# A change to a kernel

A Trainium2 kernel in raw Bass. Each change is traced through the code before it is run; then its result is given, and at the end why.

## The inputs

From the reference program:

~~~python
kernel_name = 'mk_recurrent_d1_jaxref_r4_b219f5'
_drawn_inputs = setup_inputs
def setup_inputs(seed: int=0):
    np.random.seed(seed)
    _w = jnp.asarray
    def _L0_attn_setup():
        import jax, jax.numpy as jnp
        import numpy as np
        BASE_THETA = 0.5
        K_DOP = 0.2
        K_NOR = 0.15
        K_SERO = 0.1
        DIM = 256
        key = jax.random.key(seed)
        ks = jax.random.split(key, 9)
        scale = 1.0 / np.sqrt(DIM)
        x = jax.random.normal(ks[0], (2, 512, DIM), dtype=jnp.float32)
        Wq = jax.random.normal(ks[1], (DIM, DIM), dtype=jnp.float32) * scale
        bq = jnp.zeros((DIM,), dtype=jnp.float32)
        Wk = jax.random.normal(ks[2], (DIM, DIM), dtype=jnp.float32) * scale
        bk = jnp.zeros((DIM,), dtype=jnp.float32)
        Wv = jax.random.normal(ks[3], (DIM, DIM), dtype=jnp.float32) * scale
        bv = jnp.zeros((DIM,), dtype=jnp.float32)
        Wo = jax.random.normal(ks[4], (DIM, DIM), dtype=jnp.float32) * scale
        bo = jnp.zeros((DIM,), dtype=jnp.float32)
        return {'x': x, 'Wq': Wq, 'bq': bq, 'Wk': Wk, 'bk': bk, 'Wv': Wv, 'bv': bv, 'Wo': Wo, 'bo': bo}
    _L0_attn_in = _L0_attn_setup()
    def _L0_ffn_setup():
        import jax, jax.numpy as jnp
        import numpy as np
        TOP_K = 2
        key = jax.random.key(seed)
        k1, k2, k3 = jax.random.split(key, 3)
        B, S, H, E = (4, 512, 256, 8)
        x = jax.random.normal(k1, (B, S, H), dtype=jnp.float32)
        gate_w = jax.random.normal(k2, (E, H), dtype=jnp.float32) / np.sqrt(H)
        gate_b = jnp.zeros((E,), dtype=jnp.float32)
        expert_w = jax.random.normal(k3, (E, H, H), dtype=jnp.float32) / np.sqrt(H)
        expert_b = jnp.zeros((E, H), dtype=jnp.float32)
        return {'x': x, 'gate_w': gate_w, 'gate_b': gate_b, 'expert_w': expert_w, 'expert_b': expert_b}
    _L0_ffn_in = _L0_ffn_setup()
    _d = {'L0_attn_x': _L0_attn_in['x'], 'L0_attn_Wq': _L0_attn_in['Wq'], 'L0_attn_bq': _L0_attn_in['bq'], 'L0_attn_Wk': _L0_attn_in['Wk'], 'L0_attn_bk': _L0_attn_in['bk'], 'L0_attn_Wv': _L0_attn_in['Wv'], 'L0_attn_bv': _L0_attn_in['bv'], 'L0_attn_Wo': _L0_attn_in['Wo'], 'L0_attn_bo': _L0_attn_in['bo'], 'L0_ffn_gate_w': _L0_ffn_in['gate_w'], 'L0_ffn_gate_b': _L0_ffn_in['gate_b'], 'L0_ffn_expert_w': _L0_ffn_in['expert_w'], 'L0_ffn_expert_b': _L0_ffn_in['expert_b']}
    _x0 = _d['L0_attn_x']
    _d['L0_attn_x'] = jax.random.normal(jax.random.fold_in(jax.random.key(seed), 1), (1, 4096, 256), dtype=_x0.dtype)
    del _x0
    return _d
def setup_inputs(seed=0):
    import zlib
    import numpy as np
    out = dict(_drawn_inputs(seed))
    spreads = {'L0_attn_bq': (0.0, 0.8),
     'L0_attn_bk': (0.0, 0.8),
     'L0_attn_bv': (0.0, 0.342),
     'L0_attn_bo': (0.0, 0.342),
     'L0_ffn_gate_b': (0.0, 0.8),
     'L0_ffn_expert_b': (0.0, 0.8)}
    factors = {}
    for name, (base, spread) in spreads.items():
        noise = np.random.default_rng([zlib.crc32(name.encode()), seed]).standard_normal(out[name].shape)
        drawn = base * np.exp(spread * noise) if base else spread * noise
        out[name] = jnp.asarray(drawn.astype(out[name].dtype))
    for name, factor in factors.items():
        out[name] = (out[name] * factor).astype(out[name].dtype)
    return out
~~~

## The kernel

This version passes the check below. Parts that the changes do not touch are left out, as marked.

~~~python
from contextlib import ExitStack
import concourse.bass as bass
from concourse import mybir
F32 = mybir.dt.float32
F32R = mybir.dt.float32r
I32 = mybir.dt.int32
U32 = mybir.dt.uint32
ALU = mybir.AluOpType
ACT = mybir.ActivationFunctionType
AX = mybir.AxisListType
P = 128
S = 4096
D = 256
KD = D // P
E = 8
NT = S // P
GT = 2
NG = NT // GT
GW = GT * P
BANK = 512
VG = D + E
EPS = 1e-5
RSQRT_MAGIC = float(0x5F3759DF)
BATCHES = (2, 3, 5, 6)
BEND = [sum(BATCHES[:n + 1]) for n in range(len(BATCHES))]
BT = max(BATCHES) * GT
UT = 2
UR = UT * P
NU = 2 * S // UR + E - 1
XBUF = 3
REGION = S + UR
SPARE = E - 1
XROWS = E * REGION + SPARE * UR
XPARTS = (4, 12, 16)
XEND = [sum(XPARTS[:n + 1]) for n in range(len(XPARTS))]
NB = S // GW
KPC = 4
CPB = NT // KPC
NS = NB * CPB
RING = 12
EXP_LAG = 10
SHIFT_LAG = 9
PV_LAG = 12
PBUF = 2
VW = D + 2
EARLY = 7
UNITS = (0, 0, 0, 0, 0, 20, 19)
def after(engine, semaphore, count):
    if count > 0:
        engine.wait_ge(semaphore, count)
class Steps:
    def __init__(self, engine, semaphore):
        self.engine, self.semaphore, self.n = engine, semaphore, 0
    def count(self, instruction):
        self.n += 1
        instruction.then_inc(self.semaphore, 1)
    def wait(self):
        self.engine.wait_ge(self.semaphore, self.n)
    def wait_for(self, instruction):
        self.count(instruction)
        self.wait()
def passes(hi, lo, moving_hi, moving_lo):
    return ((hi, moving_hi), (hi, moving_lo), (lo, moving_hi))
def build(nc, x, wq, wk, wv, wo_t, small, gate_0, expert_rows, expert_0, bo, out):
    xs_dram = nc.dram_tensor("expert_rows_scratch", [XROWS, D], F32).ap()
    ys_dram = nc.dram_tensor("expert_out_scratch", [NU * UR, D], F32).ap()
    xt_dram = nc.dram_tensor("xn_t_scratch", [NG, 2, P, KD, GW], F32).ap()
    x2, out2 = x[0], out[0]
    ctx = ExitStack()
    with ctx:
        def sb(name, shape, dt=F32, where=ctx, side="left"):
            return where.enter_context(nc.sbuf_tensor(name, shape, dt, side=side))
        def ps(name, shape, where):
            return where.enter_context(nc.psum_tensor(name, shape, F32))
        def sem(name):
            return ctx.enter_context(nc.semaphore(name))
        ident = sb("ident", [P, P])
        k_hi = sb("k_hi", [P, KD, S], F32R)
        k_lo = sb("k_lo", [P, KD, S], F32R)
        with ExitStack() as shared:
            wq_f = sb("wq_f", [P, KD, D], F32, shared)
            wk_f = sb("wk_f", [P, KD, D], F32, shared)
        xq = [(sb("xq_hi0", [P, KD, GW], F32R), sb("xq_lo0", [P, KD, GW], F32R))]
        slot = sb("slot", [P, NT, 2], U32)
        y_row = sb("y_row", [P, NT, 2], U32)
        weight = sb("weight", [P, NT, 2])
        k_ready, k_hi_done, k_lo_done, v_lo = map(sem, ("k_ready", "k_hi_done", "k_lo_done", "v_lo"))
        st_stored = [sem(f"st_stored{f}") for f in range(NG)]
        scattered = [sem(f"scattered{b}") for b in range(len(BATCHES))]
        ones_set, counted, weighted, slots_done = map(sem, ("ones_set", "counted", "weighted", "slots_done"))
        ffn = ExitStack()
        ew_hi = sb("ew_hi", [P, KD, E * D], F32R, ffn, "right")
        with ExitStack() as shared:
            ew = sb("ew", [P, KD, E * D], F32, shared, "right")
        ew_lo = sb("ew_lo", [P, KD, E * D], F32R, ffn, "right")
        idx = sb("idx", [P, NU], F32, ffn, "right")
        count = sb("count", [P, E], F32, ffn, "right")
        ends = sb("ends", [1, E], I32, ffn, "right")
        skip = sb("skip", [P, E], F32, ffn, "right")
        zeros = sb("zeros", [P, P], F32, ffn, "right")
        table = sb("table", [1, 2, NU], I32, ffn, "right")
        ew_low, padded = sem("ew_low"), sem("padded")
        phase12 = ExitStack()
        x_all = sb("x_all", [P, NT, D], F32, phase12, "right")
        a_hi = sb("a_hi", [P, KD, D], F32R, phase12, "right")
        a_lo = sb("a_lo", [P, KD, D], F32R, phase12, "right")
        vg_hi = sb("vg_hi", [P, KD, VG], F32R, phase12, "right")
        vg_lo = sb("vg_lo", [P, KD, VG], F32R, phase12, "right")
        ew0 = sb("ew0", [P, E * D], F32, phase12, "right")
        tri = sb("tri", [P, P], F32, phase12, "right")
        ones = sb("ones", [P, P], F32, phase12, "right")
        not0 = sb("not0", [P, 1], F32, phase12, "right")
        stats = sb("stats", [P, NT, 6], F32, phase12, "right")
        total = sb("total", [P, NT], F32, phase12, "right")
        spread = sb("spread", [P, NT], F32, phase12, "right")
        var = sb("var", [P, NT], F32, phase12, "right")
        newton = sb("newton", [P, NT], F32, phase12, "right")
        rstd = sb("rstd", [P, NT], F32, phase12, "right")
        shift = sb("shift", [P, NT], F32, phase12, "right")
        rev = sb("rev", [P, 1, E], F32, phase12, "right")
        logits = sb("logits", [P, NT, E], F32, phase12, "right")
        top1 = sb("top1", [P, BT, 1], F32, phase12, "right")
        top2 = sb("top2", [P, BT, 1], F32, phase12, "right")
        rank1 = sb("rank1", [P, BT, 1], F32, phase12, "right")
        rank2 = sb("rank2", [P, BT, 1], F32, phase12, "right")
        equal = sb("equal", [P, BT, E], F32, phase12, "right")
        rest = sb("rest", [P, BT, E], F32, phase12, "right")
# ... lines 128 to 132 left out
        before = sb("before", [P, 1, E], F32, phase12, "right")
        gexp = sb("gexp", [P, BT, E + 1], F32, phase12, "right")
        gsum = sb("gsum", [P, BT, 1], F32, phase12, "right")
        ginv = sb("ginv", [P, BT, 1], F32, phase12, "right")
        ps_x = ps("ps_x", [P, 2, KD, GW], phase12)
        ps_r = ps("ps_r", [P, BANK], phase12)
        ps_a = ps("ps_a", [P, KD, D], phase12)
        EW_PARTS = [(k, slice(h, h + E * D // 2)) for k in (1, 0) for h in (0, E * D // 2)]
# ... lines 141 to 149 left out
        def group(a, f):
            return a[:, :, f * GW:(f + 1) * GW]
        def xn_transposes(pe, f):
            pe.wait_ge(xn_ready, f + 1)
            after(pe, xt_lo, f - 1)
            for t in range(GT):
                for k in range(KD):
                    tr = nc.tensor.transpose(ps_x[:, f % 2, k, t * P:(t + 1) * P],
                                             x_all[:, f * GT + t, k * P:(k + 1) * P], ident[:])
            tr.then_inc(xt_ready, 1)
        def normalise(act, f):
            part = next(n for n, end in enumerate(XEND) if f * GT < end)
            act.wait_ge(ln_done[part], 1)
            for t in range(GT):
                tile = f * GT + t
                last = nc.scalar.activation(x_all[:, tile, 1:], x_all[:, tile, 1:], ACT.Identity,
                                            scale=rstd[:, tile:tile + 1], bias=shift[:, tile:tile + 1])
            last.then_inc(xn_ready, 1)
        def xn_high(act, f):
            act.wait_ge(xt_ready, f + 1)
            nc.scalar.copy(group(k_hi, f), ps_x[:, f % 2]).then_inc(xt_hi, 1)
        def xn_low(dve, f):
            dve.wait_ge(xt_hi, f + 1)
            nc.vector.tensor_tensor(group(k_lo, f), ps_x[:, f % 2], group(k_hi, f).bitcast(F32), ALU.subtract
                                    ).then_inc(xt_lo, 1)
        def statistics(dve, tiles):
            for tile in tiles:
                part = next(n for n, end in enumerate(XEND) if tile < end)
                dve.wait_ge(x_part[part], 16)
                nc.vector.bn_stats(stats[:, tile, :], x_all[:, tile, :]).then_inc(stats_done, 1)
        def layer_norm_terms(engine, unit, step, part, beside=None):
            tiles = slice(XEND[part] - XPARTS[part], XEND[part])
# ... lines 182 to 202 left out
        with nc.Block() as block:
            with ExitStack() as ph:
# ... lines 205 to 219 left out
                def load_x(engine, n):
                    tiles = slice(XEND[n] - XPARTS[n], XEND[n])
                    engine.dma_start(x_all[:, tiles, :], x2[tiles.start * P:tiles.stop * P, :].rearrange("(t p) d -> p t d", p=P)
                                     ).then_inc(x_part[n], 16)
                def rows(a):
                    return a.rearrange("(k p) n -> p k n", p=P)
                def less_first(unit, full, raw, col):
                    for k in range(KD):
                        unit.tensor_scalar(full[:, k, 1:], raw[:, k, 1:], raw[:, k, 0:1], None, ALU.subtract)
                    return unit.tensor_copy(full[:, :, 0:1], small_sb[:, :, E + col:E + col + 1])
                @block.sync
                def _(sp):
                    load_x(sp, 0)
                    sp.dma_start(wv_sb[:], rows(wv)).then_inc(v_in, 16)
                    sp.dma_start(wo_sb[:], rows(wo_t)).then_inc(o_in, 16)
                    load_x(sp, 1)
                    load_x(sp, 2)
                    sp.dma_start(wq_sb[:], rows(wq)).then_inc(qk_in, 16)
                    sp.dma_start(wk_sb[:], rows(wk)).then_inc(qk_in, 16)
                    sp.dma_start(ew0[:], expert_0.partition_broadcast(P)).then_inc(ew0_in, 16)
                    for k in (1, 0):
                        sp.dma_start(ew[:, k, :], expert_rows[k * P:(k + 1) * P, :]).then_inc(ew_in[k], 16)
                @block.gpsimd
                def _(pool):
                    nc.gpsimd.memset(ident[:], 0.0).then_inc(pool_const, 1)
                    nc.gpsimd.iota(idx_i[:], [[1, NU]], base=0, channel_multiplier=0).then_inc(pool_const, 1)
                    nc.gpsimd.memset(ones[:], 1.0).then_inc(pool_const, 1)
                    nc.gpsimd.memset(tri[:], 1.0).then_inc(pool_const, 1)
                    pool.wait_ge(pool_const, 4)
                    nc.gpsimd.affine_select(out=ident[:], in_=ident[:], compare_op=ALU.not_equal, fill=1.0, base=0,
                                            pattern=[[-1, P]], channel_multiplier=1).then_inc(pool_const, 1)
                    nc.gpsimd.affine_select(out=tri[:], in_=tri[:], compare_op=ALU.is_gt, fill=0.0, base=0,
                                            pattern=[[1, P]], channel_multiplier=-1).then_inc(pool_const, 1)
                    layer_norm_terms(pool, nc.gpsimd, Steps(pool, ln_steps[1]), 1)
# ... lines 254 to 268 left out
                def _(act):
                    act.dma_start(small_sb[:], small).then_inc(small_in, 16)
                    act.dma_start(gw0[:], gate_0.partition_broadcast(P)).then_inc(gate_in, 16)
                    act.dma_start(bo_sb[:], bo).then_inc(o_in, 16)
                    normalise(act, 0)
                    xn_high(act, 0)
                    normalise(act, 1)
                    act.wait_ge(v_product, 1)
                    nc.scalar.copy(vg_hi[:, :, 0:D], ps_b[:]).then_inc(v_high, 1)
                @block.vector
                def _(dve):
# ... lines 280 to 292 left out
                    def fold_values():
                        dve.wait_ge(v_in, 16)
                        dve.wait_ge(small_in, 16)
                        less_first(nc.vector, wv_f, wv_sb, 2).then_inc(v_folded, 1)
# ... lines 297 to 316 left out
            A_STEP = 11
            ENDS_STEP = NG + 3
            def load_queries(sp, j):
                after(sp, scores, CPB * (j - 1))
                for n, part in enumerate(xq[j % 2]):
                    sp.dma_start(part[:].bitcast(F32), xt_dram[j, n]).then_inc(xq_loaded[j % 2], 16)
            def ps_k(g):
                return ps_v[:, g // 2 % 2, g % 2].rearrange("p (k n) -> p k n", k=KD)
            @block.sync
            def _(sp):
                def pad(first_row):
                    sp.dma_start(xs_dram[first_row, :].rearrange("(p t) d -> p (t d)", t=UT).rearrange("p (c n) -> p c n", n=P),
                                 zeros[:].rearrange("p (o n) -> p o n", o=1).broadcast_to([P, UT * D // P, P])
                                 ).then_inc(padded, 16)
# ... lines 331 to 344 left out
            def _(pool):
                layer_norm_terms(pool, nc.gpsimd, Steps(pool, ln_steps[2]), 2)
                for b, end in enumerate(BEND):
# ... lines 348 to 358 left out
                    for tile in range((end - BATCHES[b]) * GT, end * GT):
                        for n in range(2):
                            pool.indirect_dma_start(xs_dram[:, :], bass.IndirectOffsetOnAxis(slot[:, tile, n:n + 1], 0),
                                                    x_all[:, tile, :], None).then_inc(scattered[b], 16)
            @block.tensor
            def _(pe):
# ... lines 365 to 387 left out
                def ranks(b):
                    n = BATCHES[b] * GT
                    pe.wait_ge(both_done, b + 1)
                    after(pe, cum_done, b)
                    out = ps_r[:, 0:BT * E].rearrange("p (t e) -> p t e", e=E)
                    nc.tensor.matmul(out[:, 0:n], ones[:], before[:].broadcast_to([P, n, E]), start=True, stop=False)
                    for back in range(1, n):
                        nc.tensor.matmul(out[:, 0:n], ones[:], both[:, BT - back:BT - back + n], start=False, stop=False)
                    nc.tensor.matmul(out[:, 0:n], tri[:], both[:, BT:BT + n], start=False, stop=True).then_inc(rank_ready, 1)
# ... lines 397 to 425 left out
            def _(act):
                def split_v(f):
                    act.wait_ge(vg_ready, f + 1)
                    nc.scalar.copy(vals[:, f * GT:(f + 1) * GT, 0:D], ps_v[:, f % 2, :, 0:D])
                    nc.scalar.copy(logits[:, f * GT:(f + 1) * GT, :], ps_v[:, f % 2, :, D:VG]).then_inc(v_hi, 1)
                def split_k(g):
                    act.wait_ge(k_ready, g + 1)
                    act.wait_ge(st_stored[g], 32)
                    nc.scalar.copy(group(k_hi, g), ps_k(g)).then_inc(k_hi_done, 1)
                def expert_high(n):
                    k, half = EW_PARTS[n]
                    act.wait_ge(ew_diff, n + 1)
                    nc.scalar.copy(ew_hi[:, k, half], ew[:, k, half]).then_inc(ew_high, 1)
                def gate_exp(b):
                    n = BATCHES[b] * GT
                    act.wait_ge(diff_ready, b + 1)
                    nc.scalar.activation(gexp[:, 0:n], gexp[:, 0:n], ACT.Exp).then_inc(gexp_ready, 1)
# ... lines 443 to 450 left out
                for f in range(2, 2 * NG):
# ... lines 452 to 457 left out
                    if f == A_STEP + 1:
                        act.wait_ge(a_product, 1)
                        nc.scalar.copy(a_hi[:], ps_a[:]).then_inc(a_high, 1)
                    if f < NG:
                        split_v(f)
# ... lines 463 to 469 left out
            def _(dve):
                gate = Steps(dve, gate_steps)
                def split_v(f):
                    dve.wait_ge(v_hi, f + 1)
                    nc.vector.tensor_tensor(vals[:, f * GT:(f + 1) * GT, VW:VW + D], ps_v[:, f % 2, :, 0:D],
                                            vals[:, f * GT:(f + 1) * GT, 0:D].bitcast(F32), ALU.subtract
                                            ).then_inc(v_lo, 1)
                def split_k(g):
                    dve.wait_ge(k_hi_done, g + 1)
                    nc.vector.tensor_tensor(group(k_lo, g), ps_k(g), group(k_hi, g).bitcast(F32), ALU.subtract
                                            ).then_inc(k_lo_done, 1)
                def expert_diff(n):
                    k, half = EW_PARTS[n]
                    dve.wait_ge(ew0_in, 16)
                    dve.wait_ge(ew_in[k], 16)
                    nc.vector.scalar_tensor_tensor(ew[:, k, half], ew0[:, half], not0[:] if k == 0 else -1.0, ew[:, k, half],
                                                   ALU.mult, ALU.add).then_inc(ew_diff, 1)
                def expert_low(n):
                    k, half = EW_PARTS[n]
                    dve.wait_ge(ew_high, n + 1)
                    nc.vector.tensor_tensor(ew_lo[:, k, half], ew[:, k, half], ew_hi[:, k, half].bitcast(F32),
                                            ALU.subtract).then_inc(ew_low, 1)
                def batch(b):
                    n = BATCHES[b] * GT
                    return n, slice(BEND[b] * GT - n, BEND[b] * GT)
                def pick_first(b):
                    n, tiles = batch(b)
                    dve.wait_ge(v_hi, BEND[b])
                    after(dve, diff_ready, b)
                    gate.wait_for(nc.vector.tensor_reduce(top1[:, 0:n], logits[:, tiles], AX.X, ALU.max))
# ... lines 500 to 532 left out
                def logit_diffs(b):
                    n, tiles = batch(b)
                    after(dve, weighted, b)
                    nc.vector.tensor_tensor(gexp[:, 0:n, E:], top2[:, 0:n], top1[:, 0:n], ALU.subtract)
                    nc.vector.tensor_tensor(gexp[:, 0:n, 0:E], logits[:, tiles], top1[:, 0:n].broadcast_to([P, n, E]),
                                            ALU.subtract).then_inc(diff_ready, 1)
                def gate_weights(b):
                    n, tiles = batch(b)
                    dve.wait_ge(gexp_ready, b + 1)
                    gate.wait_for(nc.vector.tensor_reduce(gsum[:, 0:n], gexp[:, 0:n, 0:E], AX.X, ALU.add))
                    gate.wait_for(nc.vector.reciprocal(ginv[:, 0:n], gsum[:, 0:n]))
                    nc.vector.tensor_scalar(weight[:, tiles, 0:1], ginv[:, 0:n], 0.5, None, ALU.mult)
                    nc.vector.scalar_tensor_tensor(weight[:, tiles, 1:2], gexp[:, 0:n, E:], 0.5, ginv[:, 0:n],
                                                   ALU.mult, ALU.mult).then_inc(weighted, 1)
# ... lines 547 to 557 left out
                for f in range(2, 2 * NG):
                    if f + 2 < NG:
                        xn_low(dve, f + 2)
                    if f in BEND[1:]:
                        pick_first(BEND.index(f))
                        pick_second(BEND.index(f))
                    if f - 1 in BEND[1:]:
                        slots(BEND.index(f - 1))
                    if f < NG:
                        split_v(f)
                    else:
                        split_k(f - NG)
                    if f - 1 in BEND[1:]:
                        logit_diffs(BEND.index(f - 1))
                    if f == A_STEP + 1:
                        dve.wait_ge(a_high, 1)
                        nc.vector.tensor_tensor(a_lo[:], ps_a[:], a_hi[:].bitcast(F32), ALU.subtract).then_inc(a_low, 1)
                    if f - 3 in BEND:
                        gate_weights(BEND.index(f - 3))
                    if f - NG - 1 in range(len(EW_PARTS)):
                        expert_diff(f - NG - 1)
                    if f - NG - 4 in range(len(EW_PARTS)):
                        expert_low(f - NG - 4)
                    if f == ENDS_STEP + 1:
                        dve.wait_ge(rank_ready, len(BATCHES) + 1)
                        nc.vector.tensor_copy(ends[:], ps_r[0:1, 0:E])
                        nc.vector.scalar_tensor_tensor(count[:], idx[:, 0:E], -float(REGION), ps_r[:, 0:E], ALU.mult, ALU.add
                                                       ).then_inc(counted, 1)
            phase12.close()
            att = ExitStack()
            th = sb("th", [P, KPC, GW], F32, att)
            zmax = sb("zmax", [P, KPC, GW], F32, att)
            ring = [sb(f"ring{n}", [P, KPC, GW], F32, att) for n in range(EARLY)]
            ps_s = ps("ps_s", [P, 2, KPC, GW], att)
            xr = sb("xr", [P, XBUF, UT, D], F32, ffn, "right")
            xt2_hi = sb("xt2_hi", [P, 2, KD, UR], F32R, ffn, "right")
            xt2_lo = sb("xt2_lo", [P, 2, KD, UR], F32R, ffn, "right")
            y_sb = sb("y_sb", [P, 2, UT, D], F32, ffn, "right")
            ffn_ps = ExitStack()
            ps_t = ps("ps_t", [P, 2, KD, UR], ffn_ps)
            ps_y = ps("ps_y", [P, 2, UT, D], ffn_ps)
            th_done, a_done, c_done, tz_done, b_done = map(sem, ("th_done", "a_done", "c_done", "tz_done", "b_done"))
            table_steps, table_ready = sem("table_steps"), sem("table_ready")
            xr_loaded = [sem(f"xr_loaded{n}") for n in range(XBUF)]
            y_stored = [sem("y_stored0"), sem("y_stored1")]
            t_ready, t_hi, t_lo, y_ready, y_out = map(sem, ("t_ready", "t_hi", "t_lo", "y_ready", "y_out"))
            TABLE_STEP = 2
            UEND = [sum(UNITS[:n + 1]) for n in range(EARLY)]
            def units(s):
                return range(UEND[s] - UNITS[s], UEND[s])
            third = ps_y[:].rearrange("p a t d -> p (a t) d")
            UNITS_FROM = next(s for s in range(EARLY) if UNITS[s])
            assert UNITS_FROM == 5
            def chunk_ps(s):
                return third if s in (1, 4) else ps_s[:, {2: 1, 3: 0}.get(s, s % 2)]
            def score(s):
                j, c = s // CPB, s % CPB
                for kt in range(KPC):
                    key = slice((c * KPC + kt) * P, (c * KPC + kt + 1) * P)
                    n = 0
                    for k in range(KD):
                        for left, right in passes(k_hi[:, k, key], k_lo[:, k, key],
                                                  xq[j % 2][0][:, k, :], xq[j % 2][1][:, k, :]):
                            mm = nc.tensor.matmul(chunk_ps(s)[:, kt, :], left, right, start=n == 0, stop=n == 3 * KD - 1)
                            n += 1
                mm.then_inc(scores, 1)
            def tanh_half(act, s):
                act.wait_ge(scores, s + 1)
                after(act, a_done, s)
                nc.scalar.activation(th[:], chunk_ps(s), ACT.Tanh, scale=0.5).then_inc(th_done, 1)
            def tanh_full(act, s):
                act.wait_ge(a_done, s + 1)
                nc.scalar.activation(chunk_ps(s), chunk_ps(s), ACT.Tanh).then_inc(tz_done, 1)
            def running_max(dve, s):
                dve.wait_ge(th_done, s + 1)
                if s % CPB == 0:
                    nc.vector.tensor_scalar(zmax[:], chunk_ps(s), 0.0, None, ALU.max).then_inc(c_done, 1)
                else:
                    dve.wait_ge(c_done, s)
                    nc.vector.scalar_tensor_tensor(zmax[:], chunk_ps(s), 0.0, zmax[:], ALU.max, ALU.max).then_inc(c_done, 1)
            def add_relu(s):
                nc.vector.scalar_tensor_tensor(ring[s % RING][:], chunk_ps(s), 0.0, th[:], ALU.max, ALU.add).then_inc(a_done, 1)
            def theta(dve, s):
                dve.wait_ge(tz_done, s + 1)
                er = ring[s % RING]
                nc.vector.scalar_tensor_tensor(er[:], chunk_ps(s), 1.5, er[:], ALU.mult, ALU.add).then_inc(b_done, 1)
            @block.sync
            def _(sp):
                def load_unit(u):
                    after(sp, t_ready, u - XBUF + 1)
                    row = sp.value_load(table[0:1, 0, u:u + 1], min_val=0, max_val=XROWS - UR)
                    sp.dma_start(xr[:, u % XBUF].rearrange("p t d -> p (t d)"),
                                 xs_dram[bass.ds(row, UR), :].rearrange("(p t) d -> p (t d)", t=UT)
                                 ).then_inc(xr_loaded[u % XBUF], 16)
                for f in range(NG):
                    sp.wait_ge(st_stored[f], 32)
# ... lines 654 to 661 left out
            def _(pe):
                def transposes(u):
                    pe.wait_ge(xr_loaded[u % XBUF], 16 * (u // XBUF + 1))
                    after(pe, t_lo, u - 1)
                    for t in range(UT):
                        for k in range(KD):
                            tr = nc.tensor.transpose(ps_t[:, u % 2, k, t * P:(t + 1) * P],
                                                     xr[:, u % XBUF, t, k * P:(k + 1) * P], ident[:])
                    tr.then_inc(t_ready, 1)
                def experts(u, col):
                    pe.wait_ge(t_lo, u + 1)
                    after(pe, y_out, u - 1)
                    for t in range(UT):
                        n = 0
                        for k in range(KD):
                            hi, lo = (a[:, u % 2, k, t * P:(t + 1) * P] for a in (xt2_hi, xt2_lo))
                            for left, right in passes(hi, lo, *(w[:, k, bass.ds(col, D)] for w in (ew_hi, ew_lo))):
                                mm = nc.tensor.matmul(ps_y[:, u % 2, t, :], left, right, start=n == 0, stop=n == 3 * KD - 1)
                                n += 1
                    mm.then_inc(y_ready, 1)
# ... lines 682 to 684 left out
                pe.wait_ge(counted, 1)
                for s in range(EARLY):
                    after(pe, b_done, {2: 0, 3: 1, 4: 2, 5: 3, 6: 4}.get(s, 0))
                    score(s)
                    for u in units(s):
                        if u == 0:
                            pe.wait_ge(table_ready, 1)
                            transposes(0)
                            pe.wait_ge(b_done, UNITS_FROM)
                        col = pe.value_load(table[0:1, 1, u:u + 1], min_val=0, max_val=(E - 1) * D)
                        if u + 1 < NU:
                            transposes(u + 1)
                        experts(u, col)
            @block.scalar
            def _(act):
                def split(u):
                    act.wait_ge(t_ready, u + 1)
                    after(act, y_ready, u - 1)
                    nc.scalar.copy(xt2_hi[:, u % 2], ps_t[:, u % 2]).then_inc(t_hi, 1)
                def evict(u):
                    act.wait_ge(y_ready, u + 1)
                    after(act, y_stored[u % 2], 16 * (u // 2))
                    nc.scalar.copy(y_sb[:, u % 2], ps_y[:, u % 2]).then_inc(y_out, 1)
                def store_unit(u):
                    act.wait_ge(y_out, u + 1)
                    act.dma_start(ys_dram[u * UR:(u + 1) * UR, :].rearrange("(p t) d -> p t d", t=UT), y_sb[:, u % 2]
                                  ).then_inc(y_stored[u % 2], 16)
                act.wait_ge(weighted, len(BATCHES))
                for s in range(EARLY):
                    if s < UNITS_FROM:
                        tanh_half(act, s)
                    if 1 <= s <= UNITS_FROM:
                        tanh_full(act, s - 1)
                    for n, u in enumerate(units(s)):
                        if u == 0:
                            split(0)
                        if u + 1 < NU:
                            split(u + 1)
                        if n == 0:
                            tanh_half(act, s)
                        if n == 2:
                            tanh_full(act, s)
                        if u > 0:
                            evict(u - 1)
                            store_unit(u - 1)
                evict(NU - 1)
                store_unit(NU - 1)
            @block.vector
            def _(dve):
                step = Steps(dve, table_steps)
                def low(u):
                    dve.wait_ge(t_hi, u + 1)
                    nc.vector.tensor_tensor(xt2_lo[:, u % 2], ps_t[:, u % 2], xt2_hi[:, u % 2].bitcast(F32), ALU.subtract
                                            ).then_inc(t_lo, 1)
                room, room2 = (ring[n][:].rearrange("p k q -> p (k q)") for n in (TABLE_STEP + 1, EARLY - 1))
                tiles, last, bound = room[:, 896:904], room[:, 904:912], room[:, 920:936]
                most = S // UR
                def across(a, n, m):
                    return a.rearrange("p (n o) -> p n o", o=1).broadcast_to([P, n, m])
                def down(a, n, m):
                    return a.rearrange("p (o m) -> p o m", o=1).broadcast_to([P, n, m])
                def unit_table():
                    passed = room[:, 0:NU * E].rearrange("p (i e) -> p i e", e=E)
                    full = room[:, 512:640].rearrange("p (e m) -> p e m", e=E)
                    upto = room[:, 640:704].rearrange("p (e f) -> p e f", e=E)
                    expert, row = room[:, 704:704 + NU], room[:, 768:768 + NU]
                    dve.wait_ge(counted, 1)
                    nc.vector.tensor_tensor(upto, across(idx[:, 0:E], E, E), down(idx[:, 0:E], E, E), ALU.is_ge)
                    step.wait_for(nc.vector.tensor_scalar(bound, idx[:, 0:most], float(UR), None, ALU.mult))
                    step.wait_for(nc.vector.tensor_tensor(full, across(count[:], E, most), down(bound, E, most), ALU.is_gt))
                    step.wait_for(nc.vector.tensor_reduce(tiles, full, AX.X, ALU.add))
                    nc.vector.tensor_scalar(skip[:], tiles, -float(UR), float(REGION), ALU.mult, ALU.add)
                    step.wait_for(nc.vector.tensor_tensor(upto, upto, down(tiles, E, E), ALU.mult))
                    step.wait_for(nc.vector.tensor_reduce(last, upto, AX.X, ALU.add))
                    step.wait_for(nc.vector.tensor_tensor(passed, across(idx[:], NU, E), down(last, NU, E), ALU.is_ge))
                    step.wait_for(nc.vector.tensor_reduce(expert, passed, AX.X, ALU.add))
                    nc.vector.tensor_scalar(expert, expert, float(E - 1), float(D), ALU.min, ALU.mult)
                    step.wait_for(nc.vector.tensor_tensor(passed, passed, down(skip[:], NU, E), ALU.mult))
                    step.wait_for(nc.vector.tensor_reduce(row, passed, AX.X, ALU.add))
                    step.wait_for(nc.vector.scalar_tensor_tensor(row, idx[:], float(UR), row, ALU.mult, ALU.add))
                    nc.vector.tensor_copy(table[:, 0, :], row[0:1])
                    nc.vector.tensor_copy(table[:, 1, :], expert[0:1]).then_inc(table_ready, 1)
                    dve.wait_ge(table_ready, 1)
                def result_rows():
                    pairs = NT * 2
                    passed = room2[:, 0:pairs * E].rearrange("p (i e) -> p i e", e=E)
                    row, skipped, region = room2[:, 512:576], room2[:, 576:640], room2[:, 640:648]
                    nc.vector.tensor_copy(row, slot[:].rearrange("p t n -> p (t n)"))
                    step.wait_for(nc.vector.tensor_scalar(region, idx[:, 0:E], float(REGION), float(REGION), ALU.mult, ALU.add))
                    step.wait_for(nc.vector.tensor_tensor(passed, across(row, pairs, E), down(region, pairs, E), ALU.is_ge))
                    step.wait_for(nc.vector.tensor_tensor(passed, passed, down(skip[:], pairs, E), ALU.mult))
                    step.wait_for(nc.vector.tensor_reduce(skipped, passed, AX.X, ALU.add))
                    step.wait_for(nc.vector.tensor_tensor(y_row[:].rearrange("p t n -> p (t n)"), row, skipped, ALU.subtract))
                def rows_gone(b):
                    dve.wait_ge(scattered[b], 16 * 2 * GT * BATCHES[b])
                for s in range(EARLY):
                    if 3 <= s:
                        rows_gone(min(s - 3, 2))
                    if s < UNITS_FROM:
                        running_max(dve, s)
                        add_relu(s)
                    if 1 <= s <= UNITS_FROM:
                        theta(dve, s - 1)
                    if s == TABLE_STEP:
                        rows_gone(0)
                        unit_table()
                    for n, u in enumerate(units(s)):
                        if u == 6:
                            rows_gone(2)
                            result_rows()
                        if u == 0:
                            low(0)
                        if u + 1 < NU:
                            low(u + 1)
                        if n == 0:
                            running_max(dve, s)
                        if n == 1:
                            add_relu(s)
                        if n == 3:
                            theta(dve, s)
            ffn_ps.close()
            ffn.close()
            with ExitStack() as ph:
                yg = sb("yg", [P, GT, 2, D], F32, ph)
                x_in3 = sb("x_in3", [P, 2, D], F32, ph)
                xq.append((sb("xq_hi1", [P, KD, GW], F32R, ph), sb("xq_lo1", [P, KD, GW], F32R, ph)))
                top_z = sb("top_z", [P, 2, 1, GW], F32, ph)
                p_hi = sb("p_hi", [P, PBUF, KPC, GW], F32R, ph)
                p_lo = sb("p_lo", [P, PBUF, KPC, GW], F32R, ph)
                zfold = sb("zfold", [P, GW], F32, ph)
                row_max = sb("row_max", [P, 2, 1], F32, ph)
                rinv = sb("rinv", [P, 2, 1], F32, ph)
                ring += [sb(f"ring{n}", [P, KPC, GW], F32, ph) for n in range(EARLY, RING)]
                ps_m = ps("ps_m", [P, 2, GW], ph)
                ps_w = ps("ps_w", [P, 2, D], ph)
                ps_o = ps("ps_o", [P, 2, BANK], ph)
                x_loaded, out_stored = [sem("x_loaded0"), sem("x_loaded1")], [sem("out_stored0"), sem("out_stored1")]
                yg_loaded = [sem("yg_loaded0"), sem("yg_loaded1")]
                folded, zt_ready, max_done, top_ready, top_done = map(sem, ("folded", "zt_ready", "max_done", "top_ready", "top_done"))
                d_done, exp_done, p_hi_done, p_lo_done, pv_done = map(sem, ("d_done", "exp_done", "p_hi_done", "p_lo_done", "pv_done"))
                d_last, p_lo_last = sem("d_last"), sem("p_lo_last")
                y1_done, mix_done, tanh_done, g_done = map(sem, ("y1_done", "mix_done", "tanh_done", "g_done"))
                rinv_done, gated, att_done = map(sem, ("rinv_done", "gated", "att_done"))
                LAST = NS - CPB
                LOW_LAST = LAST - 2
                last_o = ps_s[:, 0].rearrange("p k n -> p (k n)").rearrange("p (q n) -> p q n", q=GT)
                q_done = sem("q_done")
                def gather_step(j, q, n):
                    return CPB * j + PV_LAG + GT * q + n
                def scale_step(j, q):
                    return CPB * j + PV_LAG + 3 + q
                @block.sync
                def _(sp):
                    def load_x_rows(i):
                        par = i % 2
                        after(sp, out_stored[par], 16 * (i // 2))
                        sp.dma_start(x_in3[:, par], x2[i * P:(i + 1) * P, :]).then_inc(x_loaded[par], 16)
                    def store_out(i):
                        par = i % 2
                        sp.wait_ge(att_done, i + 1)
                        sp.dma_start(out2[i * P:(i + 1) * P, :], x_in3[:, par]).then_inc(out_stored[par], 16)
                    for par in range(2):
                        sp.wait_ge(y_stored[par], 16 * ((NU + 1 - par) // 2))
                    sp.wait_ge(y_out, NU)
                    load_queries(sp, 1)
                    sp.wait_ge(scores, EARLY + 1)
                    load_x_rows(0)
                    load_x_rows(1)
                    for j in range(NB):
                        if j + 2 < NB:
                            load_queries(sp, j + 2)
                        if j >= 1:
                            for i in (2 * j - 2, 2 * j - 1):
                                store_out(i)
                                load_x_rows(i + 2)
                    for i in (NT - 2, NT - 1):
                        store_out(i)
                    for par in range(2):
                        sp.wait_ge(out_stored[par], 16 * NT // 2)
                @block.tensor
                def _(pe):
                    def weigh(s):
                        j, c, buf = s // CPB, s % CPB, s % PBUF
# ... lines 868 to 873 left out
                        for q in range(GT):
# ... lines 875 to 877 left out
                            row = slice(q * P, (q + 1) * P)
                            for kt in range(KPC):
                                v = vals[:, c * KPC + kt, :]
                                hi, lo = p_hi[:, buf, kt, row], p_lo[:, buf, kt, row]
                                begin, end = c == 0 and kt == 0, c == CPB - 1 and kt == KPC - 1
                                nc.tensor.matmul(o[:, 0:VW], hi, v[:, 0:VW], start=begin, stop=False, skip_group_check=True)
                                nc.tensor.matmul(o[:, 0:D], hi, v[:, VW:VW + D], start=False, stop=False, skip_group_check=True)
                                mm = nc.tensor.matmul(o[:, 0:VW], lo, v[:, 0:VW], start=False, stop=end, skip_group_check=True)
                            if s == NS - 1:
                                mm.then_inc(q_done, 1)
                        if s < NS - 1:
                            mm.then_inc(pv_done, 1)
                    def maxima(j):
                        pe.wait_ge(folded, j)
                        for q in range(GT):
                            mm = nc.tensor.transpose(ps_m[:, 0, q * P:(q + 1) * P], zfold[:, q * P:(q + 1) * P], ident[:])
                        mm.then_inc(zt_ready, 1)
                    pe.wait_ge(ones_set, 1)
                    for s in range(EARLY, NS + PV_LAG):
                        j, c = s // CPB, s % CPB
                        if s < NS:
# ... lines 899 to 915 left out
                def _(act):
                    def weigh_first(j, q):
                        i = GT * j + q
                        act.wait_ge(yg_loaded[q], 32 * (j + 1))
                        after(act, g_done, i)
                        nc.scalar.activation(ps_w[:, 0], yg[:, q, 0], ACT.Identity, scale=weight[:, i, 0:1]).then_inc(y1_done, 1)
                    def shift_rows(j):
                        act.wait_ge(top_ready, j)
                        after(act, d_done, CPB * (j - 2))
                        nc.scalar.copy(top_z[:, (j - 1) % 2, 0, :], ps_m[:, 1, :]).then_inc(top_done, 1)
                    def gate_tanh(i):
                        act.wait_ge(mix_done, i + 1)
                        nc.scalar.activation(ps_w[:, 1], yg[:, i % GT, 1], ACT.Tanh).then_inc(tanh_done, 1)
                    for s in range(EARLY, NS + PV_LAG):
# ... lines 930 to 935 left out
                        if 0 <= e < NS:
# ... lines 937 to 945 left out
                            after(act, pv_done, e - PBUF + 1)
                            nc.scalar.copy(p_hi[:, e % PBUF], er[:]).then_inc(p_hi_done, 1)
                        if s < NS:
                            tanh_full(act, s)
# ... lines 950 to 955 left out
                def _(dve):
                    def mix(i):
                        dve.wait_ge(y1_done, i + 1)
                        g = yg[:, i % GT, 1]
                        nc.vector.scalar_tensor_tensor(g, g, weight[:, i, 1:2], ps_w[:, 0], ALU.mult, ALU.add).then_inc(mix_done, 1)
                    def gate(i):
                        dve.wait_ge(tanh_done, i + 1)
                        g = yg[:, i % GT, 1]
                        nc.vector.scalar_tensor_tensor(g, ps_w[:, 1], 1.0, g, ALU.add, ALU.mult).then_inc(g_done, 1)
# ... lines 965 to 987 left out
                    def shift_last(d):
                        dve.wait_ge(top_done, NB)
                        dve.wait_ge(b_done, d + 1)
                        nc.vector.tensor_tensor(ring[d % RING][:], ring[d % RING][:],
                                                top_z[:, (NB - 1) % 2].broadcast_to([P, KPC, GW]), ALU.subtract
                                                ).then_inc(d_last, 1)
                    def low_last(e):
                        dve.wait_ge(p_hi_done, e + 1)
                        dve.wait_ge(pv_done, e - PBUF + 1)
                        nc.vector.tensor_tensor(p_lo[:, e % PBUF], ring[e % RING][:], p_hi[:, e % PBUF].bitcast(F32), ALU.subtract
                                                ).then_inc(p_lo_last, 1)
                    for s in range(EARLY, NS + PV_LAG):
                        j, c = s // CPB, s % CPB
                        for q in range(GT):
                            if (s - scale_step(0, q) - 1) % CPB == 0 and s > scale_step(0, q):
                                mix(GT * ((s - scale_step(0, q) - 1) // CPB) + q)
                        if c == 0 and j <= NB:
                            dve.wait_ge(zt_ready, j)
                            nc.vector.tensor_reduce(row_max[:], ps_m[:, 0].rearrange("p (q n) -> p q n", q=GT), AX.X, ALU.max
                                                    ).then_inc(max_done, 1)
                        if LAST <= s - SHIFT_LAG < NS:
                            shift_last(s - SHIFT_LAG)
                        if LOW_LAST <= s - EXP_LAG < NS:
                            low_last(s - EXP_LAG)
                        if s < NS:
                            running_max(dve, s)
                            after(dve, p_lo_done, s - RING + 1)
                            add_relu(s)
                            if c == CPB - 1:
                                dve.wait_ge(c_done, s + 1)
                                after(dve, zt_ready, j)
                                nc.vector.tensor_reduce(zfold[:], zmax[:].rearrange("p k q -> p q k"), AX.X, ALU.max
                                                        ).then_inc(folded, 1)
                        for q in range(GT):
                            if (s - scale_step(0, q) - 1) % CPB == 0 and s > scale_step(0, q):
                                gate(GT * ((s - scale_step(0, q) - 1) // CPB) + q)
                        if s >= PV_LAG and (s - PV_LAG) % CPB == CPB - 1:
                            if s - PV_LAG < NS - 1:
                                outputs((s - PV_LAG) // CPB)
                            else:
                                last_outputs()
                        if s < NS:
                            theta(dve, s)
                @block.gpsimd
                def _(pool):
                    def gather(j, q, n):
                        i = GT * j + q
                        if j == 0:
                            for par in range(2):
                                pool.wait_ge(y_stored[par], 16 * ((NU + 1 - par) // 2))
                        after(pool, att_done, GT * (j - 1) + q + 1)
                        pool.indirect_dma_start(yg[:, q, n, :], None, ys_dram[:, :],
                                                bass.IndirectOffsetOnAxis(y_row[:, i, n:n + 1], 0)).then_inc(yg_loaded[q], 16)
                    for s in range(EARLY, NS + PV_LAG):
                        d, e = s - SHIFT_LAG, s - EXP_LAG
                        if 0 <= d < LAST:
                            pool.wait_ge(top_done, d // CPB + 1)
                            pool.wait_ge(b_done, d + 1)
                            nc.gpsimd.tensor_tensor(ring[d % RING][:], ring[d % RING][:],
                                                    top_z[:, d // CPB % 2].broadcast_to([P, KPC, GW]), ALU.subtract
                                                    ).then_inc(d_done, 1)
                        if 0 <= e < LOW_LAST:
                            pool.wait_ge(p_hi_done, e + 1)
                            after(pool, pv_done, e - PBUF + 1)
                            nc.gpsimd.tensor_tensor(p_lo[:, e % PBUF], ring[e % RING][:], p_hi[:, e % PBUF].bitcast(F32), ALU.subtract
                                                    ).then_inc(p_lo_done, 1)
                        for q in range(GT):
# ... lines 1055 to 1060 left out
def kernel(**inputs):
# ... lines 1062 to 1064 left out
    def given(name):
        return np.asarray(inputs[name])
# ... lines 1067 to 1084 left out
    for name, a in arrays.items():
        a = np.ascontiguousarray(a)
        feeds[f"in_{name}"] = a
        args.append(nc.dram_tensor(f"in_{name}", a.shape, mybir.dt.from_np(a.dtype), kind="ExternalInput").ap())
    out = nc.dram_tensor("out_y", [1, S, D], F32, kind="ExternalOutput").ap()
# ... lines 1090 to 1093 left out
~~~

## The check

Each version is built for the chip and then run in the instruction-level simulator with its race detector on. The run must end, and the outputs must be finite and agree with the reference within bounds. A version can fail by a data race, a semaphore race, a deadlock, NaN or inf, wrong values, a read of memory that it has not written, or a refusal by the build. The simulator fills memory that was never written with NaN and refuses most reads of bytes that still belong to an earlier tile.

## Change 1, to the kernel above

~~~diff
--- before.py
+++ after.py
@@ -89,6 +89,13 @@
         scattered = [sem(f"scattered{b}") for b in range(len(BATCHES))]
         ones_set, counted, weighted, slots_done = map(sem, ("ones_set", "counted", "weighted", "slots_done"))
         ffn = ExitStack()
+        with ExitStack() as shared:
+            ew0 = sb("ew0", [P, E * D], F32, shared, "right")
+        with ExitStack() as shared:
+            xr = sb("xr", [P, XBUF, UT, D], F32, shared, "right")
+            y_sb0 = sb("y_sb0", [P, UT, D], F32, shared, "right")
+        xq.append((sb("xq_hi1", [P, KD, GW], F32R, ctx, "right"), sb("xq_lo1", [P, KD, GW], F32R, ctx, "right")))
+        sb("behind_queries", [P, E * D - 2 * KD * GW], F32, ffn, "right")
         ew_hi = sb("ew_hi", [P, KD, E * D], F32R, ffn, "right")
         with ExitStack() as shared:
             ew = sb("ew", [P, KD, E * D], F32, shared, "right")
@@ -106,7 +113,6 @@
         a_lo = sb("a_lo", [P, KD, D], F32R, phase12, "right")
         vg_hi = sb("vg_hi", [P, KD, VG], F32R, phase12, "right")
         vg_lo = sb("vg_lo", [P, KD, VG], F32R, phase12, "right")
-        ew0 = sb("ew0", [P, E * D], F32, phase12, "right")
         tri = sb("tri", [P, P], F32, phase12, "right")
         ones = sb("ones", [P, P], F32, phase12, "right")
         not0 = sb("not0", [P, 1], F32, phase12, "right")
@@ -589,10 +595,9 @@
             zmax = sb("zmax", [P, KPC, GW], F32, att)
             ring = [sb(f"ring{n}", [P, KPC, GW], F32, att) for n in range(EARLY)]
             ps_s = ps("ps_s", [P, 2, KPC, GW], att)
-            xr = sb("xr", [P, XBUF, UT, D], F32, ffn, "right")
             xt2_hi = sb("xt2_hi", [P, 2, KD, UR], F32R, ffn, "right")
             xt2_lo = sb("xt2_lo", [P, 2, KD, UR], F32R, ffn, "right")
-            y_sb = sb("y_sb", [P, 2, UT, D], F32, ffn, "right")
+            y_sb = [y_sb0, sb("y_sb1", [P, UT, D], F32, ffn, "right")]
             ffn_ps = ExitStack()
             ps_t = ps("ps_t", [P, 2, KD, UR], ffn_ps)
             ps_y = ps("ps_y", [P, 2, UT, D], ffn_ps)
@@ -704,10 +709,10 @@
                 def evict(u):
                     act.wait_ge(y_ready, u + 1)
                     after(act, y_stored[u % 2], 16 * (u // 2))
-                    nc.scalar.copy(y_sb[:, u % 2], ps_y[:, u % 2]).then_inc(y_out, 1)
+                    nc.scalar.copy(y_sb[u % 2][:], ps_y[:, u % 2]).then_inc(y_out, 1)
                 def store_unit(u):
                     act.wait_ge(y_out, u + 1)
-                    act.dma_start(ys_dram[u * UR:(u + 1) * UR, :].rearrange("(p t) d -> p t d", t=UT), y_sb[:, u % 2]
+                    act.dma_start(ys_dram[u * UR:(u + 1) * UR, :].rearrange("(p t) d -> p t d", t=UT), y_sb[u % 2][:]
                                   ).then_inc(y_stored[u % 2], 16)
                 act.wait_ge(weighted, len(BATCHES))
                 for s in range(EARLY):
@@ -777,20 +782,21 @@
                     step.wait_for(nc.vector.tensor_tensor(y_row[:].rearrange("p t n -> p (t n)"), row, skipped, ALU.subtract))
                 def rows_gone(b):
                     dve.wait_ge(scattered[b], 16 * 2 * GT * BATCHES[b])
+                def batch_of(tile):
+                    return next(b for b, end in enumerate(BEND) if tile < end * GT)
                 for s in range(EARLY):
-                    if 3 <= s:
-                        rows_gone(min(s - 3, 2))
+                    rows_gone(batch_of(KPC * s + KPC - 1))
                     if s < UNITS_FROM:
                         running_max(dve, s)
                         add_relu(s)
                     if 1 <= s <= UNITS_FROM:
                         theta(dve, s - 1)
                     if s == TABLE_STEP:
-                        rows_gone(0)
+                        rows_gone(batch_of(KPC * (s + 1) + KPC - 1))
                         unit_table()
                     for n, u in enumerate(units(s)):
                         if u == 6:
-                            rows_gone(2)
+                            rows_gone(batch_of(KPC * EARLY - 1))
                             result_rows()
                         if u == 0:
                             low(0)
@@ -807,7 +813,6 @@
             with ExitStack() as ph:
                 yg = sb("yg", [P, GT, 2, D], F32, ph)
                 x_in3 = sb("x_in3", [P, 2, D], F32, ph)
-                xq.append((sb("xq_hi1", [P, KD, GW], F32R, ph), sb("xq_lo1", [P, KD, GW], F32R, ph)))
                 top_z = sb("top_z", [P, 2, 1, GW], F32, ph)
                 p_hi = sb("p_hi", [P, PBUF, KPC, GW], F32R, ph)
                 p_lo = sb("p_lo", [P, PBUF, KPC, GW], F32R, ph)
@@ -843,10 +848,11 @@
                         par = i % 2
                         sp.wait_ge(att_done, i + 1)
                         sp.dma_start(out2[i * P:(i + 1) * P, :], x_in3[:, par]).then_inc(out_stored[par], 16)
+                    sp.wait_ge(t_ready, NU)
+                    load_queries(sp, 1)
                     for par in range(2):
                         sp.wait_ge(y_stored[par], 16 * ((NU + 1 - par) // 2))
                     sp.wait_ge(y_out, NU)
-                    load_queries(sp, 1)
                     sp.wait_ge(scores, EARLY + 1)
                     load_x_rows(0)
                     load_x_rows(1)
~~~

### Trace

1. The hunks in order.
 - `ew0` (8192 B per partition) moves from `phase12` to the head of the right stack.
 - `xr` (6144 B) and `y_sb0` (2048 B) are laid over the same 8 KiB.
 - `xq_hi1`/`xq_lo1` (4096 B) then take that space for the whole kernel, with `behind_queries` (4096 B) filling the rest until `ffn.close()`.
 - `y_sb` becomes a list; the second half is `y_sb1`.
 - `evict` and `store_unit` index that list.
 - DVE's `rows_gone` waits become `batch_of(...)`.
 - The `xq.append` in the last phase goes, so the left tensors after `x_in3` move down 4096 B.
 - `load_queries(sp, 1)` moves ahead of the `y_stored` and `y_out` waits, behind `sp.wait_ge(t_ready, NU)`.

2. Layout of the top 8 KiB, with T the right edge: `ew0` [T-8K,T); `xr` slot 0 [T-6K,T-4K), slot 1 [T-4K,T-2K), slot 2 [T-2K,T); `y_sb0` [T-8K,T-6K); `xq_hi1` [T-2K,T); `xq_lo1` [T-4K,T-2K). Queries thus lie on `xr` slots 1 and 2 only. `behind_queries` is never accessed.

3. Does it still fit? `phase12` loses 8192 B and the base gains 8192 B. In the expert phase the old right side had 6+4+4+4 = 18 KiB below `table`; now 8 KiB is above and 4+4+2 = 10 KiB below. The last phase trades 4096 B left for 4096 B right. Every peak is unchanged.

4. Is `ew0` dead when `xr` is loaded? `expert_diff` reads it; `expert_low(n)`, also on DVE, waits `ew_high >= n+1`, which ACT's `expert_high` raises after waiting `ew_diff >= n+1`, all before `unit_table`. `value_load(table...)` needs the table written after that. The waits at lines 654 to 661 are partly left out, but the table dependence existed before. `y_sb0` is first written in `evict(0)` after `y_ready`, later still. Ordered.

5. Is `xr` dead when `xq[1]` is loaded? NU = 39. Each `transposes(u)` ends in `t_ready` +1, u = 0 through 38. SP waits 39, so every read of `xr` is over, and each load was awaited by its transpose. `load_queries(1)` has `CPB * 0`, no extra wait. SP already issued all unit loads, so no cycle arises.

6. The `rows_gone` values. `batch_of(4s+3)` gives for s = 0..6: batches 0, 1, 2, 2, 2, 3, 3. The table at s = 2 uses `ring3`, waiting on tile 15, batch 2; `result_rows` uses `ring6`, batch 3. `x_all` lies 8 KiB lower, two rings. The old waits let ring 3 reach tile 3, so ring 1 now reaches at most tile 3; the new waits cover more. All scatters hang on gate work earlier in DVE order, so DVE cannot block itself. `xt2_*` and `y_sb1` lie on `x_all` tiles 22 to 31 and are written only after unit rows were loaded from the scattered data.

7. What ordering leaves with the moved `load_queries`? Before, SP waited `y_stored[0]`, `y_stored[1]` and `y_out` = 39 first, so `score(8)` and everything after it was behind the last stores. Now `xq_loaded[1]` implies only `t_ready` = 39. Consumers left to check: PSUM over `ps_y`, and SBUF over `y_sb0` and `y_sb1`.

8. PSUM: `maxima(1)` writes `ps_m` after `folded >= 1`, from DVE at s = 7, which waits `th_done >= 8`. ACT issues `tanh_half(7)` behind `evict(38)`, and the Trainium skill's PSUM page calls the ScalarE queue strict FIFO. That chain protects `ps_y`.

9. SBUF in the last phase, offsets from R (end of `ring6`): `yg` [0,4K), `x_in3` [4K,6K), `top_z` [6K,8K), `p_hi` [8K,16K), `p_lo` [16K,24K), `zfold` to 25600, `row_max` and `rinv`, then rings 7 to 11, ending near 46096 to 46144. Let g be the gap between R and `y_sb1`. `y_sb1` is [g, g+2K). `y_sb0` begins at g + 2048 + 8192 + about 1080 (`table` to `idx`) + 32768, near g + 44090. `ew_*` and `xt2_*` between them are read by PE before any later score, so rings and `p_*` there are ordered.

10. How large is g? Printed left tensors: 512 + 65536 + 4096 + 768, plus `vals` of at least 32*514*4 = 65792 if its declaration (left out) matches its slices: 136704. Then `th`, `zmax` and seven rings, 36864: R = 173568. The right side takes about 52276. Even with all 229376 B usable, g is at most 3532; any DMA scratch or unprinted left tensor reduces it. Hence `y_sb1` ends below 6K: only `yg` and `x_in3` cover it. `gather` waits both `y_stored`; `load_x_rows` follows SP's `y_stored` waits. Closed.

11. Does `ring11` reach `y_sb0`? It does when g < about 2048. The exact g depends on unprinted lines. The old waits give a clue: old ring 3 ended at R-12K and old `x_all` began at B-14K, where B = R+g, so ring 3 touched `x_all` exactly when g < 2048. The old code held `rows_gone(0)` both at s = 3 and immediately before `unit_table`, which uses ring 3, as if that overlap was real. Those waits may also have been caution, so this is evidence and not proof.

12. If they overlap, what orders `add_relu(11)` against the store of unit 38 from `y_sb0`? `evict(38)` waits `y_stored[0] >= 16 * 19`, which covers units 0 to 36. `store_unit(38)` is a DMA whose last count only SP and Pool await in printed lines. DVE at s = 11 waits `th_done >= 12`; ACT gets that from `scores`, and PE from `xq_loaded[1]`, now free of `y_stored`. Pool's first `gather` is at s = 12, `weigh_first` at 15. A DMA runs on after ACT issues it, and the Trainium skill's DMA page names the full semaphore count as the only sign of completion. No printed wait closes this pair. Before the change `load_queries` sat behind these waits, and ring 11 did not cover an output buffer.

13. Weighing. Space, names, `xr`, queries, scatter waits and PSUM all close. The open access is DVE's write of `ring11` over `y_sb0` while the store of unit 38 is unawaited. It depends on a margin the printed lines leave undecided, though the former ring 3 waits point to overlap. The forecast is a data race, with a pass quite possible if g exceeds 2 KiB.

Verdict before the run: it fails with a data race (chance of passing: 42 in 100).

### Result

The version failed with a data race.

~~~text
RaceCondition: Single-core race (core 0)
WRITE(ring11) without proper synchronization with prior op READ(y_sb0) that updates y_stored0 to 320, but this WRITE only waited on y_stored0 >= 304. The prior op is SDMA packets on HWDGE queue of Activation (qActDynamicHW) engines 0,1,2,3,4,5,6,7,8,9,10,11,12,13,14,15 (#41 on engine 0).
Prior Instruction I-4583 : ACT DMACopy wait:S[y_out]>=39 out=[dt.float32@expert_out_scratch_set+2490368:[[512, 128], [1, 512]]] in=[dt.float32@y_sb0_set:[[512, 128], [1, 512]]] queue=qActDynamicHW mode=Copy oob_is_err=True cce_op=AluOpType.bypass single_packet=False ant_dge_precooked=True  update:S[y_stored0]+=16
Current Instruction I-12796 : DVE TensorScalarPtr out=[dt.float32@ring11_set:[[1024, 128], [1, 1024]]] in=[dt.float32@ps_s_set+1024:[[2048, 128], [1, 1024]], 0, dt.float32@th_set:[[1024, 128], [1, 1024]]] op0=AluOpType.max reverse0=False op1=AluOpType.add reverse1=False apply_transpose=False is_tensor_scalar_addr=False is_scalar_tensor_tensor=True is_tensor_tensor_scan=False negate_second_output=False  update:S[a_done]++1
~~~

## Trying a fix

Step 12 found it: `add_relu(11)` writes `ring11` knowing only `y_stored0 >= 304`, from `evict(38)`, while unit 38's store out of `y_sb0` completes at 320. DVE needs that full count; waiting there keeps `load_queries(sp, 1)` early. `y_sb1` appears covered by the waits step 10 names.

~~~diff
--- before.py
+++ after.py
@@ -1019,4 +1019,6 @@
                             running_max(dve, s)
                             after(dve, p_lo_done, s - RING + 1)
+                            if s == RING - 1:
+                                dve.wait_ge(y_stored[(NU - 1) % 2], 16 * ((NU + 1) // 2))
                             add_relu(s)
                             if c == CPB - 1:
~~~

At s = 11 the wait asks for 16 * 20 = 320, the last value of `y_stored0`, so no later increment can race it. ACT has issued that store before `tanh_half(7)`, and nothing in the store needs DVE again, so no cycle arises. `ring10` ends below `y_sb0`; later uses of `ring11` follow this write. No space changes. The remaining risk is a later overlap of the shifted tensors resting on unprinted lines; a pass is likely. Chance of passing: 87 in 100.

The patched version passed the check.

The pass confirms that the wait for 320 orders the `ring11` write behind the last store from `y_sb0`, and that no second fault hid behind it in the simulator; the patched version was not run on a chip. It cures the fault. `load_queries(sp, 1)` stays early and the layout is kept; what is given up is that `add_relu(11)`, and the DVE work behind it, may run beside that store. The remark on `y_sb1` rests on step 10's assumed size of `vals`.

## Why change 1 failed

The rule: the Trainium skill's DMA page says that only the full semaphore count shows that a DMA has finished. Before the change SP's `y_stored` waits stood before `load_queries(sp, 1)`, so `score(8)` to `score(11)`, and DVE behind them, followed the last stores, and `y_sb` lay away from `ring11`. On a chip nothing else orders the overwrite after the DMA's read, so expert rows could be corrupted.

The trace in hindsight. The trace's forecast was right, and step 12 decided it. Step 8 argues from the wrong tensor: by the printed order of allocation `ps_m` lies over `ps_t`, and it is `ps_o` that lies over `ps_y`. Its conclusion still holds, since `weigh(0)` reads a `p_hi` that ACT writes behind `evict(38)`. The byte sums recount: 136704 + 36864 = 173568, and 229376 - 173568 - 52276 = 3532. Step 10 rested on an unprinted declaration of `vals`, and step 11 on an unknown gap; its inference from the former `rows_gone(0)` waits, offered as evidence only, pointed the right way, since the message shows that `ring11` does overlap `y_sb0`. Step 4 rested partly on left-out waits. The patched version leaves the other moves of the change as they were, and they are clean in the simulator.

To carry over. When a buffer read by a store DMA is moved under later tensors, or work that stood behind the store's wait is moved ahead of it, check that every later engine write over those bytes is ordered, by its own wait or through other waits, after the store's completion (here its full semaphore count), and not only after the count before the last store.
